# A change to a kernel

A Trainium2 kernel in raw Bass. Each change is traced through the code before it is run; then its result is given, and at the end why.

## The inputs

From the reference program:

~~~python
kernel_name = 'mk_macaron_d1_jaxref_r8_b28879'
_drawn_inputs = setup_inputs
def setup_inputs(seed: int=0):
    np.random.seed(seed)
    _w = jnp.asarray
    def _L0_attn_setup():
        import jax, jax.numpy as jnp
        import numpy as np
        D_MODEL = 256
        D_HEAD = 128
        N_HEADS = 16
        D_LATENT = 64
        B = 2
        S = 256
        key = jax.random.key(seed)
        ks = jax.random.split(key, 6)
        sc = 0.02
        return {'x': jax.random.normal(ks[0], (B, S, D_MODEL), jnp.float32), 'W_down': jax.random.normal(ks[1], (D_LATENT, D_MODEL), jnp.float32) * sc, 'W_uk': jax.random.normal(ks[2], (N_HEADS * D_HEAD, D_LATENT), jnp.float32) * sc, 'W_uv': jax.random.normal(ks[3], (N_HEADS * D_HEAD, D_LATENT), jnp.float32) * sc, 'W_q': jax.random.normal(ks[4], (N_HEADS * D_HEAD, D_MODEL), jnp.float32) * sc, 'W_o': jax.random.normal(ks[5], (D_MODEL, N_HEADS * D_HEAD), jnp.float32) * sc}
    _L0_attn_in = _L0_attn_setup()
    def _L0_ffn_setup():
        import jax, jax.numpy as jnp
        import numpy as np
        import math
        NUM_EXPERTS = 12
        TOP_K = 2
        CAP_FACTOR = 1.25
        key = jax.random.key(seed)
        k0, k1, k2, k3, k4 = jax.random.split(key, 5)
        B, S, H, F = (4, 512, 256, 32)
        hidden_states = jax.random.normal(k0, (B, S, H), jnp.float32)
        gate_w = jax.random.normal(k1, (NUM_EXPERTS, H), jnp.float32) * 0.02
        w1 = jax.random.normal(k2, (NUM_EXPERTS, F, H), jnp.float32) * 0.02
        w2 = jax.random.normal(k3, (NUM_EXPERTS, H, F), jnp.float32) * 0.02
        w3 = jax.random.normal(k4, (NUM_EXPERTS, F, H), jnp.float32) * 0.02
        return dict(hidden_states=hidden_states, gate_w=gate_w, w1=w1, w2=w2, w3=w3)
    _L0_ffn_in = _L0_ffn_setup()
    _d = {'L0_attn_x': _L0_attn_in['x'], 'L0_attn_W_down': _L0_attn_in['W_down'], 'L0_attn_W_uk': _L0_attn_in['W_uk'], 'L0_attn_W_uv': _L0_attn_in['W_uv'], 'L0_attn_W_q': _L0_attn_in['W_q'], 'L0_attn_W_o': _L0_attn_in['W_o'], 'L0_ffn_gate_w': _L0_ffn_in['gate_w'], 'L0_ffn_w1': _L0_ffn_in['w1'], 'L0_ffn_w2': _L0_ffn_in['w2'], 'L0_ffn_w3': _L0_ffn_in['w3']}
    _x0 = _d['L0_attn_x']
    _d['L0_attn_x'] = jax.random.normal(jax.random.fold_in(jax.random.key(seed), 1), (2, 512, 256), dtype=_x0.dtype)
    del _x0
    return _d
def setup_inputs(seed=0):
    import zlib
    import numpy as np
    out = dict(_drawn_inputs(seed))
    spreads = {}
    factors = {'L0_attn_W_down': 7.206,
     'L0_attn_W_uk': 8.0,
     'L0_attn_W_uv': 6.324,
     'L0_attn_W_q': 8.0,
     'L0_attn_W_o': 6.436,
     'L0_ffn_gate_w': 8.0,
     'L0_ffn_w1': 8.0,
     'L0_ffn_w2': 8.0,
     'L0_ffn_w3': 8.0}
    for name, (base, spread) in spreads.items():
        noise = np.random.default_rng([zlib.crc32(name.encode()), seed]).standard_normal(out[name].shape)
        drawn = base * np.exp(spread * noise) if base else spread * noise
        out[name] = jnp.asarray(drawn.astype(out[name].dtype))
    for name, factor in factors.items():
        out[name] = (out[name] * factor).astype(out[name].dtype)
    return out
~~~

## The kernel

This version passes the check below. Parts that the changes do not touch are left out, as marked.

~~~python
import concourse.bass as bass
from concourse import mybir
from contextlib import ExitStack
def bass_macaron_moe_mla_moe(
    nc: bass.Bass,
    x_in: bass.AP,
    W_down: bass.AP,
    W_uk: bass.AP,
    W_uv: bass.AP,
    W_q: bass.AP,
    W_o: bass.AP,
    gate_w: bass.AP,
    w1: bass.AP,
    w2: bass.AP,
    w3: bass.AP,
    out: bass.AP,
):
    F32 = mybir.dt.float32
    BF16 = mybir.dt.bfloat16
    FP16 = mybir.dt.float16
    I32 = mybir.dt.int32
    ALU = mybir.AluOpType
    ACT = mybir.ActivationFunctionType
    AX = mybir.AxisListType
    P = 128
    B, SEQ, D = x_in.shape
    T = B * SEQ
    NB = T // P
    SB = SEQ // P
    DC = D // P
    HALF = T // 2
    HB = HALF // P
    E, F, _ = w1.shape
    EF = E * F
    FC = EF // P
    EPC = P // F
    CAP = -(-T * 5 // (E * 4))
    LAT = W_down.shape[0]
    H = W_uk.shape[0] // P
    NP = H // 2
    SCALE = 1.0 / float(P) ** 0.5
    EPS = 1e-5
    HUGE = 1.5e38
    FAR = 3.4e38
    HEAD_UNITS = [[(0, 2, 0), (0, 0, 3 * P)], [(0, 3, 0)], [(0, 1, 0), (1, 1, 2 * P)],
                  [(1, 2, 0), (1, 0, 3 * P)], [(1, 3, 0)]]
    HU = len(HEAD_UNITS)
    UNITS = 2 * HU
    LAST_UNIT = [2, 4]
    SCORE_BANK = [0, 1, 7, 2, 0, 1, 2, 0, 1, 7]
    HELD_BY = [-3, -2, -1, -4, 0, 1, 3, 4, 5, None]
    Y_BANK = [0, 1, 2, 3, 4, 6, 0, 1]
    XT_BANK = [[6, 7], [4, 7]]
    M_BANK = [4, 5, 4, 5]
    N_BANK = [7, 6, 5, 3]
    LAT_BANK = [2, 1]
    FIRST_QUERY_BANK = [4, 0]
    OUT_BANK = [2, 0, 1, 7, 3, 2, 5, 4]
    x_d = x_in.rearrange("b s d -> (b s) d").rearrange("(n p) d -> p n d", p=P)
    out_d = out.rearrange("b s d -> (b s) d").rearrange("(n p) d -> p n d", p=P)
    ctx = ExitStack()
    with ctx:
        def sb(name, shape, dt):
            return ctx.enter_context(nc.sbuf_tensor(name, shape, dt))
        def sem(name):
            return ctx.enter_context(nc.semaphore(name))
        ident = sb("ident", [P, P], F32)
        identb = sb("identb", [P, P], BF16)
        tri = sb("tri", [P, P], BF16)
        onesb = sb("onesb", [P, P], BF16)
        maskneg = sb("maskneg", [P, SB * P], BF16)
        rank_i = sb("rank_i", [P, NB, E], I32)
        rank = sb("rank", [P, NB, E], F32)
        sel = sb("sel", [P, FC, P], BF16)
        X = sb("X", [P, NB, D], F32)
        xn = sb("xn", [P, NB, D], F32)
        xT = sb("xT", [P, DC, HALF], F32)
        xT_hi = sb("xT_hi", [P, DC, T], FP16)
        xT_lo = sb("xT_lo", [P, DC, T], FP16)
        st = sb("st", [P, NB, 6], F32)
        mv = sb("mv", [P, NB, 2], F32)
# ... lines 82 to 90 left out
        def within_cT(size, dt):
            at = taken[0]
            taken[0] += size * (2 if dt == F32 else 1)
            assert taken[0] <= NP * 2 * NB * P
            piece = cT_flat[:, at:taken[0]]
            return piece.bitcast(F32) if dt == F32 else piece
        hT_hi = within_cT(FC * T, BF16).rearrange("p (j t) -> p j t", j=FC)
# ... lines 98 to 138 left out
        Mq = [sb("Mq_hi", [P, DC, H, LAT], BF16), sb("Mq_lo", [P, DC, H, LAT], BF16)]
# ... lines 140 to 149 left out
        craw = sb("craw", [P, B, SB, LAT + 1], F32)
        cst = sb("cst", [P, B, SB, LAT], F32)
        bank = [ctx.enter_context(nc.psum_tensor(f"bank{i}", [P, 512], F32)) for i in range(8)]
# ... lines 153 to 199 left out
        n_lo = sem("n_lo")
# ... lines 201 to 204 left out
        u_ps = sem("u_ps")
        u_hi = sem("u_hi")
        u_lo = sem("u_lo")
# ... lines 208 to 210 left out
        prob_ready = sem("prob_ready")
# ... lines 212 to 214 left out
        ctx_ps = sem("ctx_ps")
        rsum_ready = sem("rsum_ready")
        ctx_free = sem("ctx_free")
        cst_ready = sem("cst_ready")
        chi_ready = sem("chi_ready")
        clo_ready = sem("clo_ready")
        chi_last = sem("chi_last")
        clo_last = sem("clo_last")
        cT_early = sem("cT_early")
# ... lines 224 to 229 left out
        def weight_splits():
            for n, wT in enumerate((w1T, w3T)):
                for c in range(DC):
                    yield bank[2 * n + c][:, 0:EF], [t[:, c, :] for t in wT]
            yield bank[4][:, 0:2 * D], [t[:, 0:2, :].rearrange("p j d -> p (j d)") for t in w2T]
            yield bank[5][:, 0:D], [t[:, 2, :] for t in w2T]
            src = bank[5][:, D:D + DC * LAT].rearrange("p (c l) -> p c l", c=DC)
            yield src.unsqueeze(2).to_broadcast([P, DC, 2, LAT]), [t[:, :, :, :] for t in wdT]
        N_W = 2 * DC + 3
        GATE_AT = D + DC * LAT
        def turned_lat(part):
            return bank[6][:, :].bitcast(BF16).rearrange("p (n r l) -> p n r l", n=NB, r=2)[:, :, part, :]
        def tokens(t):
            return slice(t * HALF, (t + 1) * HALF)
        def blk(n):
            return slice(n * P, (n + 1) * P)
        def beyond(i, j):
            return isinstance(i, int) and i * UNITS + j >= NP * UNITS
        @block.sync
        def _(sp):
# ... lines 250 to 265 left out
            def transpose_context(i, first, until, done):
                for part, c in enumerate((c_hi, c_lo)):
                    sp.dma_start_transpose(cT[:, i, part, first:until, :],
                                           c[:, i, first:until, :].rearrange("p n c -> p (n c)")).then_inc(done, 16)
            for i in range(NP):
                for t in range(2):
                    sp.wait_ge(u_lo, i * 2 + (t + 1))
                    for side in range(2):
                        for part in range(2):
                            sp.dma_start(uc[LAT * part:LAT * (part + 1), i * 2 + side:i * 2 + side + 1, tokens(t)],
                                         stage[LAT * side:LAT * (side + 1), part:part + 1, tokens(t)]).then_inc(u_moved[t], 16)
                if i >= 2:
                    sp.wait_ge(clo_ready, B + 2 * B * (i - 1))
                    transpose_context(i - 2, 0, NB, cT_early)
            sp.wait_ge(clo_ready, B + 2 * B * (NP - 1))
            transpose_context(NP - 2, 0, NB, cT_mid)
            for b in range(B):
                sp.wait_ge(clo_ready, B + 2 * B * (NP - 1) + b + 1)
                sp.wait_ge(clo_last, b + 1)
                transpose_context(NP - 1, SB * b, SB * (b + 1), cT_last[b])
# ... lines 286 to 290 left out
        def _(pool):
# ... lines 292 to 316 left out
            def wo_low(c, part):
                pool.wait_ge(wo_hi, 2 * c + part // 2 + 1)
                cols = slice(part * (H * P // 4), (part + 1) * (H * P // 4))
                nc.gpsimd.tensor_tensor(wo_hl[1][:, c, cols], wo[:, c, cols], wo_hl[0][:, c, cols], ALU.subtract).then_inc(wo_lo, 1)
# ... lines 321 to 361 left out
            pool.wait_ge(n_hi, 4)
            def divide_context(i, side):
                for b in range(B):
                    of_head = slice(LAT * side, LAT * (side + 1))
                    pool.wait_ge(rsum_ready, i * (2 * B) + (side * B + b + 1))
                    pool.wait_ge(ctx_free, i * (2 * B) + (side * B + B + b + 1))
                    nc.gpsimd.tensor_tensor(cst[:, b, :, :], craw[:, b, :, 0:LAT],
                                            rsum[:, b, :].unsqueeze(2).to_broadcast([P, SB, LAT]), ALU.mult).then_inc(cst_ready, 1)
                    pool.wait_ge(cst_ready, i * (2 * B) + (side * B + b + 1))
                    hi, lo = (c[:, bass.ds(i, 1), SB * b:SB * (b + 1), of_head].rearrange("p i n l -> p (i n) l") for c in (c_hi, c_lo))
                    nc.gpsimd.tensor_copy(hi, cst[:, b, :, :]).then_inc(chi_ready, 1)
                    pool.wait_ge(chi_ready, i * (2 * B) + (side * B + b + 1))
                    nc.gpsimd.tensor_tensor(lo, cst[:, b, :, :], hi, ALU.subtract).then_inc(clo_ready, 1)
            with pool.Fori(0, NP - 1) as i:
                for side in range(2):
# ... lines 377 to 380 left out
        def _(act):
            act.dma_start(X[:, HB // 2:HB, :], x_d[:, HB // 2:HB, :]).then_inc(ld["x0"], 16)
            act.dma_start(w1n[:, :, :], w1.rearrange("e f d -> (e f) d").rearrange("(j p) d -> p j d", p=P)).then_inc(ld["w1"], 16)
            act.dma_start(X[:, HB:NB, :], x_d[:, HB:NB, :]).then_inc(ld["x1"], 16)
            def layernorm_std(i, t):
                act.wait_ge(var_ready[i], t + 1)
                half = slice(t * HB, (t + 1) * HB)
                nc.scalar.activation(std[:, half], ve[:, half], ACT.Sqrt).then_inc(std_ready[i], 1)
            def wo_high(c, half):
                act.wait_ge(ld[f"wo{c}"], 16)
                cols = slice(half * (H * P // 2), (half + 1) * (H * P // 2))
                nc.scalar.copy(wo_hl[0][:, c, cols], wo[:, c, cols]).then_inc(wo_hi, 1)
            def split_xT(L, t):
                for c in range(DC):
                    act.wait_ge(xT_ps[2 * L], DC * t + c + 1)
                    nc.scalar.copy(xT_hi[:, c, tokens(t)], bank[XT_BANK[t][c]][:, :]).then_inc(xThi_ready[2 * L], 1)
                if t == 0:
                    for c in range(DC):
                        nc.scalar.copy(xT[:, c, :], bank[XT_BANK[0][c]][:, :]).then_inc(xT_32[L], 1)
            def ffn(L):
                def copy_h1(s):
                    act.wait_ge(h_ps[L], s + 1)
                    if s >= 2:
                        act.wait_ge(z_ready[L], s - 1)
                    nc.scalar.copy(h1c[:, s % 2, :], bank[2 * (s % 2)][:, :]).then_inc(h1_ready[L], 1)
                def silu(s):
                    t, j = divmod(s, FC)
                    act.wait_ge(z_ready[L], s + 1)
                    nc.scalar.activation(g[:, j, tokens(t)], g[:, j, tokens(t)], ACT.Silu).then_inc(silu_ready[L], 1)
                def split_h(s):
                    t, j = divmod(s, FC)
                    act.wait_ge(hw_ready[L], s + 1)
                    nc.scalar.copy(hT_hi[:, j, tokens(t)], g[:, j, tokens(t)]).then_inc(hThi_ready[L], 1)
                copy_h1(0)
                if L == 0:
# ... lines 416 to 420 left out
                if L == 0:
                    wo_high(0, 1)
                act.wait_ge(dlt_ready[L], 1)
                nc.scalar.activation(share[:, 0, :], dlt[:, :], ACT.Tanh, scale=-0.5)
                nc.scalar.activation(share[:, 1, :], dlt[:, :], ACT.Tanh, scale=0.5).then_inc(share_ready[L], 1)
# ... lines 426 to 443 left out
            layernorm_std(0, 0)
            for k, (src, dst) in enumerate(weight_splits()):
                act.wait_ge(w_ps, N_W if k >= N_W - 2 else k + 1)
                nc.scalar.copy(dst[0], src).then_inc(w_hi, 1)
                if k == 2 * DC - 1:
                    split_xT(0, 0)
                    layernorm_std(0, 1)
            ffn(0)
            act.wait_ge(ld["wuv"], 16)
            nc.scalar.copy(wuv_hl[0][:, :, :], wuv[:, :, :]).then_inc(wuv_hi, 1)
            layernorm_std(1, 0)
            def split_fold(k):
                act.wait_ge(m_ps, k + 1)
                hg, c = divmod(k, DC)
                nc.scalar.activation(Mq[0][:, c, 8 * hg:8 * hg + 8, :].rearrange("p h l -> p (h l)"), bank[M_BANK[k]][:, :],
                                     ACT.Copy, scale=SCALE).then_inc(m_hi, 1)
            def split_tokens(k):
                t, c = divmod(k, DC)
                act.wait_ge(xT_ps[1], k + 1)
                nc.scalar.copy(xT_hi[:, c, tokens(t)], bank[k][:, :]).then_inc(xThi_ready[1], 1)
            def split_W_q(half):
                heads = slice(H // 4 * half, H // 4 * (half + 1))
                nc.scalar.copy(wq_hl[0][:, heads, :], wq[:, H // 2:H, :][:, heads, :]).then_inc(wq_hi, 1)
            split_fold(0)
            layernorm_std(1, 1)
            nc.scalar.activation(warm[:, :], ident[:, 0:1], ACT.Exp)
            act.wait_ge(woT_ready, 16 * 2 * DC)
            act.wait_ge(ld["wq"], 16)
            split_fold(1)
            for k in range(DC):
                split_tokens(k)
            split_W_q(0)
            def split_N(k):
                act.wait_ge(n_ps, k + 1)
                nc.scalar.copy(Nv[0][:, 2 * k:2 * k + 2, :].rearrange("p h d -> p (h d)"), bank[N_BANK[k]][:, :]).then_inc(n_hi, 1)
            def split_queries(i, t):
                if not isinstance(i, int):
                    act.wait_ge(u_moved[t], i * 64)
                act.wait_ge(u_ps, i * 2 + (t + 1))
                nc.scalar.copy(stage[:, 0, tokens(t)], bank[FIRST_QUERY_BANK[t] if isinstance(i, int) and i == 0 else 7][:, :]).then_inc(u_hi, 1)
            def exponent(i, j):
                u = j % UNITS
                act.wait_ge(max_ready, i * UNITS + (j + 1))
                for n, (b, q, at) in enumerate(HEAD_UNITS[u % HU]):
                    cols = slice(at, at + P * (q + 1))
                    last = nc.scalar.activation(prob[:, u % 2, cols], bank[SCORE_BANK[u]][:, cols], ACT.Exp,
                                                bias=nmax[:, u, n:n + 1], scale=-1.0)
                last.then_inc(prob_ready, 1)
            def split(i, j):
                act.wait_ge(pT_ps, i * UNITS + (j + 1))
                nc.scalar.copy(pT_hi[:, j % 2, :], bank[3 + j % 2][:, :]).then_inc(pThi_ready, 1)
            def take_second_context(i, side):
                src = bank[6][:, 0:SB * (LAT + 1)].rearrange("p (q l) -> p q l", q=SB)
                act.wait_ge(clo_ready, i * (2 * B) + (side * B + B))
                act.wait_ge(ctx_ps, i * (2 * B) + (side * B + B))
                nc.scalar.copy(craw[:, 1, :, :], src).then_inc(ctx_free, 1)
            def attention_step(i, j, queries=True):
                side, unit = divmod(j - 1, HU)
                if not beyond(i, j + 3):
                    exponent(i, j + 3)
                if j and unit == LAST_UNIT[1]:
                    take_second_context(i, side)
                if queries and j in (1, 3):
                    split_queries(i + 1, j // 2)
                if not beyond(i, j + 2):
                    split(i, j + 2)
            def split_latents(t):
                act.wait_ge(lat_ps, t + 1)
                nc.scalar.copy(latT_hi[:, tokens(t)], bank[LAT_BANK[t]][:, :]).then_inc(lat_hi, 1)
            split_N(0)
            for k in range(DC, 2 * DC):
                split_tokens(k)
            split_N(1)
            split_W_q(1)
            act.wait_ge(ld["wuk"], 16)
            nc.scalar.copy(wuk_hl[0], wuk[:, H // 2:H, :]).then_inc(wq_hi, 1)
            split_N(2)
            split_queries(0, 0)
            split_latents(0)
            split_queries(0, 1)
            split_latents(1)
            split_N(3)
            split_fold(2)
            exponent(0, 0)
            exponent(0, 1)
            split_fold(3)
            split(0, 0)
            exponent(0, 2)
            split(0, 1)
            attention_step(0, 0)
            with act.Fori(0, NP - 1) as i:
                for j in range(1, UNITS + 1):
                    attention_step(i, j)
            for j in range(1, UNITS - 2):
                attention_step(NP - 1, j, queries=False)
            def split_last_context(b):
                act.wait_ge(ctx_free, (H - 1) * B + B + b + 1)
                nc.scalar.copy(c_hi[:, NP - 1, SB * b:SB * (b + 1), LAT:2 * LAT], cst[:, b, :, :]).then_inc(chi_last, 1)
            split_last_context(0)
            split_last_context(1)
            layernorm_std(2, 0)
            split_xT(1, 0)
            layernorm_std(2, 1)
            ffn(1)
        @block.vector
        def _(dve):
            steps = [0]
            def link(ins):
                steps[0] += 1
                ins.then_inc(dve_step, 1)
                dve.wait_ge(dve_step, steps[0])
            def variances(i, t):
                half = range(HB * t, HB * (t + 1))
                if i == 0:
                    dve.wait_ge(ld[f"x{t}"], 16 * (2 - t))
                for n in half:
                    nc.vector.bn_stats(st[:, n, :], X[:, n, :]).then_inc(st_ready, 1)
                aggregate(i, t)
            def statistics(k, n, waited):
                dve.wait_ge(x_added[k], waited)
                nc.vector.bn_stats(st[:, bass.ds(n, 1), :].rearrange("p a s -> p (a s)"),
                                   X[:, bass.ds(n, 1), :].rearrange("p a d -> p (a d)")).then_inc(st_ready, 1)
            def aggregate(i, t):
                half = range(HB * t, HB * (t + 1))
                dve.wait_ge(st_ready, NB * i + HB * (t + 1))
                for n in half:
                    last = nc.vector.bn_aggr(mv[:, n, :], st[:, n, :])
                link(last)
                nc.vector.tensor_scalar_add(ve[:, HB * t:HB * (t + 1)], mv[:, HB * t:HB * (t + 1), 1], EPS).then_inc(var_ready[i], 1)
            def normalise_tokens(i, t):
                dve.wait_ge(std_ready[i], t + 1)
                link(nc.vector.reciprocal(rstd[:, HB * t:HB * (t + 1)], std[:, HB * t:HB * (t + 1)]))
                for n in range(HB * t, HB * (t + 1)):
                    nc.vector.tensor_scalar(xn[:, n, :], X[:, n, :], mv[:, n, 0:1], rstd[:, n:n + 1],
                                            ALU.subtract, ALU.mult).then_inc(xn_ready[i], 1)
            def split_xT(L):
                for c in range(DC):
                    dve.wait_ge(xThi_ready[2 * L], DC + c + 1)
                    nc.vector.tensor_tensor(xT_lo[:, c, tokens(1)], bank[XT_BANK[1][c]][:, :], xT_hi[:, c, tokens(1)],
                                            ALU.subtract).then_inc(xTlo_ready[2 * L], 1)
            def split_weights(ks):
                for k, (src, dst) in enumerate(weight_splits()):
                    if k in ks:
                        dve.wait_ge(w_hi, N_W if k >= N_W - 2 else k + 1)
                        nc.vector.tensor_tensor(dst[1], src, dst[0], ALU.subtract).then_inc(w_lo, 1)
            def over_experts(v):
                return v.unsqueeze(2).to_broadcast([P, NB, E])
            def choose(L, src, k):
                link(nc.vector.reduce_max(top[:, k, :], src, AX.X))
                link(nc.vector.tensor_tensor(eq[:, :, :], src, over_experts(top[:, k, :]), ALU.is_equal))
                link(nc.vector.tensor_tensor(tb[:, :, :], eq[:, :, :], rank[:, :, :], ALU.mult))
                link(nc.vector.reduce_max(tr[:, k, :], tb[:, :, :], AX.X))
                nc.vector.tensor_tensor(chosen[:, k, :, :], tb[:, :, :], over_experts(tr[:, k, :]),
                                        ALU.is_equal).then_inc(chosen_ready[L], 1)
                dve.wait_ge(chosen_ready[L], k + 1)
            def ffn(L):
                def product(s):
                    t, j = divmod(s, FC)
                    dve.wait_ge(h1_ready[L], s + 1)
                    nc.vector.tensor_tensor(g[:, j, tokens(t)], h1c[:, s % 2, :], bank[2 * (s % 2) + 1][:, :],
                                            ALU.mult).then_inc(z_ready[L], 1)
                def weigh(s):
                    t, j = divmod(s, FC)
                    dve.wait_ge(wexp_ps[L], s + 1)
                    dve.wait_ge(silu_ready[L], s + 1)
                    nc.vector.tensor_tensor(g[:, j, tokens(t)], g[:, j, tokens(t)], bank[5 + 2 * (s % 2)][:, :],
                                            ALU.mult).then_inc(hw_ready[L], 1)
                def split_h(s):
                    t, j = divmod(s, FC)
                    dve.wait_ge(hThi_ready[L], s + 1)
                    nc.vector.tensor_tensor(hT_lo[:, j, tokens(t)], g[:, j, tokens(t)], hT_hi[:, j, tokens(t)],
                                            ALU.subtract).then_inc(hTlo_dve[L], 1)
# ... lines 616 to 655 left out
                for n in range(NB):
                    dve.wait_ge(y_ps[L], n + 1)
                    nc.vector.tensor_tensor(X[:, n, :], X[:, n, :], bank[Y_BANK[n]][:, 0:D], ALU.add).then_inc(x_added[2 * L], 1)
                    if L == 0:
                        if n > 0:
                            statistics(0, n - 1, n)
                        if n == HB:
                            aggregate(1, 0)
            nc.vector.memset(rsum[:, :, :], 0.0).then_inc(ctx_free, B)
            nc.vector.memset(cst[:, :, :, :], 0.0).then_inc(clo_ready, B)
            variances(0, 0)
            normalise_tokens(0, 0)
# ... lines 668 to 679 left out
            def split_fold(k):
                dve.wait_ge(m_hi, k + 1)
                hg, c = divmod(k, DC)
                hi, lo = (m[:, c, 8 * hg:8 * hg + 8, :].rearrange("p h l -> p (h l)") for m in Mq)
                nc.vector.scalar_tensor_tensor(out=lo, in0=bank[M_BANK[k]][:, :], scalar=SCALE, in1=hi,
                                               op0=ALU.mult, op1=ALU.subtract).then_inc(m_lo, 1)
            def split_tokens(k):
                t, c = divmod(k, DC)
                dve.wait_ge(xThi_ready[1], k + 1)
                nc.vector.tensor_tensor(xT_lo[:, c, tokens(t)], bank[k][:, :], xT_hi[:, c, tokens(t)],
                                        ALU.subtract).then_inc(xTlo_ready[1], 1)
# ... lines 691 to 694 left out
            def split_N(k):
                dve.wait_ge(n_hi, k + 1)
                hi, lo = (m[:, 2 * k:2 * k + 2, :].rearrange("p h d -> p (h d)") for m in Nv)
                nc.vector.tensor_tensor(lo, bank[N_BANK[k]][:, :], hi, ALU.subtract).then_inc(n_lo, 1)
            def split_queries(i, t):
                dve.wait_ge(u_hi, i * 2 + (t + 1))
                nc.vector.tensor_tensor(stage[:, 1, tokens(t)], bank[FIRST_QUERY_BANK[t] if isinstance(i, int) and i == 0 else 7][:, :], stage[:, 0, tokens(t)],
                                        ALU.subtract).then_inc(u_lo, 1)
            def row_max(i, j):
                u = j % UNITS
                dve.wait_ge(const_step, 2)
                dve.wait_ge(s_ps, i * UNITS + (j + 1))
                parts = HEAD_UNITS[u % HU]
                src = bank[SCORE_BANK[u]]
                for n, (b, q, at) in enumerate(parts):
                    last = nc.vector.tensor_tensor_reduce(
                        out=src[:, at:at + P * (q + 1)], in0=src[:, at:at + P * (q + 1)], in1=maskneg[:, SEQ - P * (q + 1):SEQ],
                        scale=-1.0, scalar=FAR, op0=ALU.add, op1=ALU.min, accum_out=nmax[:, u, n:n + 1])
                last.then_inc(max_ready, 1)
            def split(i, j):
                dve.wait_ge(pThi_ready, i * UNITS + (j + 1))
                nc.vector.tensor_tensor(pT_lo[:, j % 2, :], bank[3 + j % 2][:, :], pT_hi[:, j % 2, :],
                                        ALU.subtract).then_inc(pTlo_ready, 1)
            def take_context(i, side, b):
                src = bank[5 + b][:, 0:SB * (LAT + 1)].rearrange("p (q l) -> p q l", q=SB)
                dve.wait_ge(clo_ready, i * (2 * B) + (side * B + 1 + b))
                dve.wait_ge(ctx_ps, i * (2 * B) + (side * B + b + 1))
                nc.vector.tensor_copy(craw[:, b, :, :], src).then_inc(ctx_free, 1)
            def invert_sums(i, side):
                dve.wait_ge(ctx_free, i * (2 * B) + (side * B + 2 * B))
                nc.vector.reciprocal(rsum[:, :, :], craw[:, :, :, LAT]).then_inc(rsum_ready, B)
            def normalise_last(b):
                src = bank[5 + b][:, 0:SB * (LAT + 1)].rearrange("p (q l) -> p q l", q=SB)
                dve.wait_ge(clo_ready, (H - 1) * B + 1 + b)
                dve.wait_ge(ctx_ps, (H - 1) * B + b + 1)
                nc.vector.reciprocal(rsum[:, b, :], src[:, :, LAT]).then_inc(rsum_ready, 1)
                dve.wait_ge(rsum_ready, (H - 1) * B + b + 1)
                nc.vector.tensor_tensor(cst[:, b, :, :], src[:, :, 0:LAT],
                                        rsum[:, b, :].unsqueeze(2).to_broadcast([P, SB, LAT]), ALU.mult).then_inc(ctx_free, 1)
            def attention_step(i, j, queries=True):
                side, unit = divmod(j - 1, HU)
                if j and unit == LAST_UNIT[0]:
                    take_context(i, side, 0)
                if not beyond(i, j + 1):
                    split(i, j + 1)
                if not beyond(i, j + 4):
                    row_max(i, j + 4)
                if queries and j in (1, 3):
                    split_queries(i + 1, j // 2)
                if j and unit == LAST_UNIT[-1]:
                    invert_sums(i, side)
            def split_latents(t):
                dve.wait_ge(lat_hi, t + 1)
                nc.vector.tensor_tensor(latT_lo[:, tokens(t)], bank[LAT_BANK[t]][:, :], latT_hi[:, tokens(t)],
                                        ALU.subtract).then_inc(lat_lo, 1)
            for k in range(2):
                split_N(k)
            split_queries(0, 0)
            split_N(2)
            split_latents(0)
            split_queries(0, 1)
            split_latents(1)
            split_N(3)
            split_fold(2)
            row_max(0, 0)
            row_max(0, 1)
            dve.wait_ge(lat_ps, 3)
            for part in range(2):
                last = nc.vector.tensor_copy(lat[:, :, part * (LAT + 1):part * (LAT + 1) + LAT], turned_lat(part))
            last.then_inc(lat_ready, 1)
            split_fold(3)
            row_max(0, 2)
            split(0, 0)
            row_max(0, 3)
            attention_step(0, 0)
            for i in range(NP - 1):
                for j in range(1, UNITS + 1):
                    attention_step(i, j)
            for j in range(1, UNITS - 2):
                attention_step(NP - 1, j, queries=False)
            def split_last_context(b):
                dve.wait_ge(chi_last, b + 1)
                hi, lo = (c[:, NP - 1, SB * b:SB * (b + 1), LAT:2 * LAT] for c in (c_hi, c_lo))
                nc.vector.tensor_tensor(lo, cst[:, b, :, :], hi, ALU.subtract).then_inc(clo_last, 1)
            def add_attention(n):
                dve.wait_ge(attn_ps, n + 1)
                nc.vector.tensor_tensor(X[:, n, :], X[:, n, :], bank[OUT_BANK[n]][:, 0:D], ALU.add).then_inc(x_added[1], 1)
            normalise_last(0)
            split(NP - 1, UNITS - 1)
            split_last_context(0)
            normalise_last(1)
            split_last_context(1)
            for n in range(NB):
                add_attention(n)
                statistics(1, n, n + 1)
# ... lines 790 to 798 left out
        def _(pe):
            mm = nc.tensor.matmul
            def split_product(dst, left, right, K, start=True, stop=True):
                terms = [(0, 0, k) for k in range(K)] + [(0, 1, k) for k in range(K)] + [(1, 0, k) for k in range(K)]
                for n, (a, b, k) in enumerate(terms):
                    last = mm(dst, left(k)[a], right(k)[b], start=start and n == 0, stop=stop and n == len(terms) - 1)
                return last
            def transpose_xn(i, t, banks):
                pe.wait_ge(xn_ready[i], HB * (t + 1))
                for c in range(DC):
                    for n in range(HB):
                        last = nc.tensor.transpose(bank[banks[c]][:, blk(n)], xn[:, HB * t + n, blk(c)], ident[:, :])
                    last.then_inc(xT_ps[i], 1)
# ... lines 812 to 826 left out
            def ffn(L):
                HIDDEN = [(0, n, w, k) for n in range(2) for w in range(2) for k in range(DC)]
                HI = len(HIDDEN)
# ... lines 830 to 850 left out
                def spread(s):
                    t, j = divmod(s, FC)
                    if s >= 2:
                        pe.wait_ge(hw_ready[L], s - 1)
                    mm(bank[5 + 2 * (s % 2)][:, :], sel[:, j, :], wgtT[:, tokens(t)], start=True, stop=True).then_inc(wexp_ps[L], 1)
                def logits(n):
                    if n % HB == 0:
# ... lines 858 to 870 left out
                def second_half():
                    if L == 0:
                        pe.wait_ge(w_lo, 2 * DC + 1)
                    else:
                        pe.wait_ge(x_added[1], NB)
                    pe.wait_ge(xT_32[L], DC)
                    transpose_xn(2 * L, 1, XT_BANK[1])
                FIRST, SECOND = (slice(k * NB * E, (k + 1) * NB * E) for k in range(2))
                def rank_within(k, start, stop):
                    pe.wait_ge(chosen_ready[L], k + 1)
                    dst = bank[5][:, (FIRST, SECOND)[k]]
                    picks = chosen[:, k, :, :].rearrange("p n e -> p (n e)")
                    mm(dst, tri[:, :], picks, start=start, stop=False)
                    for n in range(1, NB):
                        last = mm(dst[:, n * E:NB * E], onesb[:, :], picks[:, 0:(NB - n) * E], start=False, stop=stop and n == NB - 1)
                    return last
                def positions_of_first():
                    pe.wait_ge(chosen_ready[L], 1)
                    blank = wgt_hl[:, 0:3, P // 2:P]
                    mm(bank[5][:, 0:2 * NB * E].rearrange("p (n c) -> p n c", n=3), tri[:, :], blank, start=True, stop=False)
                    rank_within(0, False, False)
                    for n in range(NB):
                        mm(bank[5][:, SECOND].rearrange("p (n e) -> p n e", n=NB), onesb[:, :],
                           chosen[:, 0, n, :].unsqueeze(1).to_broadcast([P, NB, E]), start=False, stop=False)
                def positions():
                    rank_within(1, False, True).then_inc(pos_ps[L], 1)
                def transpose_weights():
                    pe.wait_ge(wgt_ready[L], 1)
                    for n in range(NB):
                        last = nc.tensor.transpose(bank[6][:, :].bitcast(BF16)[:, blk(n)], wgt_hl[:, n, :], identb[:, :])
                    last.then_inc(wgtT_ps[L], 1)
# ... lines 902 to 945 left out
            for _ in range(12):
                mm(bank[7][:, :], onesb[:, :], onesb[:, :].unsqueeze(1).to_broadcast([P, 512 // P, P]), start=True, stop=True)
            pe.wait_ge(const_step, 2)
            for n, (wn, key) in enumerate(((w1n, "w1"), (w3n, "w3"))):
# ... lines 950 to 958 left out
            def fold_W_q(k):
                hg, c = divmod(k, DC)
                if hg == 0 and M_BANK[k] in Y_BANK:
                    pe.wait_ge(x_added[0], Y_BANK.index(M_BANK[k]) + 1)
                for h in range(8):
                    dst = bank[M_BANK[k]][:, LAT * h:LAT * (h + 1)]
                    if hg == 0:
                        last = mm(dst, wq[:, h, blk(c)], wuk[:, h, :], start=True, stop=True)
                    else:
                        last = split_product(dst, lambda _: [w[:, h, blk(c)] for w in wq_hl], lambda _: [w[:, h, :] for w in wuk_hl], 1)
                last.then_inc(m_ps, 1)
            for k in range(2):
                fold_W_q(k)
            pe.wait_ge(x_added[0], NB)
            def fold_W_o(k):
                for h in range(4):
                    side = h % 2
                    last = split_product(bank[N_BANK[k]][LAT * side:LAT * (side + 1), D * (h // 2):D * (h // 2 + 1)],
                                         lambda _: [w[:, 4 * k + h, :] for w in wuv_hl],
                                         lambda _: [w[:, 4 * k + h, :] for w in woT], 1)
                last.then_inc(n_ps, 1)
            def queries(i, t):
                first = isinstance(i, int) and i == 0
                if not first:
                    pe.wait_ge(u_lo, i * 2 + t)
                split_product(bank[FIRST_QUERY_BANK[t] if first else 7][:, :],
                              lambda k: [m[:, k, bass.ds(i * 2, 2), :].rearrange("p h l -> p (h l)") for m in Mq],
                              lambda k: [xT_hi[:, k, tokens(t)], xT_lo[:, k, tokens(t)]], DC).then_inc(u_ps, 1)
            def scores(i, j):
                u = j % UNITS
                first_use = {0: 0, 2: 1}
                if u in first_use:
                    pe.wait_ge(u_moved[first_use[u]], i * 64 + 64 * (j // UNITS + 1))
                if HELD_BY[u] is None:
                    if not (isinstance(i, int) and i == NP - 1):
                        pe.wait_ge(u_lo, i * 2 + 4)
                else:
                    held = HELD_BY[u] + j - u
                    if not (isinstance(i, int) and i * UNITS + held < 0):
                        pe.wait_ge(prob_ready, i * UNITS + (held + 1))
                dst = bank[SCORE_BANK[u]]
                for n, (b, q, at) in enumerate(HEAD_UNITS[u % HU]):
                    cols = slice(at, at + P * (q + 1))
                    keys = slice(SEQ * b, SEQ * b + P * (q + 1))
                    queries_of = uc[:, i * 2 + j // HU, SEQ * b + P * q:SEQ * b + P * (q + 1)]
                    mm(dst[:, cols], queries_of, latT_hi[:, keys], start=True, stop=False)
                    last = mm(dst[:, cols], queries_of, latT_lo[:, keys], start=False, stop=True)
                last.then_inc(s_ps, 1)
            def transposes(i, j):
                pe.wait_ge(prob_ready, i * UNITS + (j + 1))
                if not (isinstance(i, int) and i == 0 and j < 2):
                    pe.wait_ge(pTlo_ready, i * UNITS + (j - 1))
                for k in range(SB):
                    last = nc.tensor.transpose(bank[3 + j % 2][:, blk(k)], prob[:, j % 2, blk(k)], ident[:, :])
                last.then_inc(pT_ps, 1)
            def context(i, j):
                unit = j % HU
                if unit == 0 or unit == 2:
                    pe.wait_ge(ctx_free, i * (2 * B) + (j // HU * B + unit // 2 + 1))
                pe.wait_ge(pTlo_ready, i * UNITS + (j + 1))
                for b, q, at in HEAD_UNITS[unit]:
                    dst = bank[5 + b][:, q * (LAT + 1):(q + 1) * (LAT + 1)]
                    for k in range(q + 1):
                        n = SB * b + k
                        p_hi, p_lo = (p[:, j % 2, at + P * k:at + P * (k + 1)] for p in (pT_hi, pT_lo))
                        mm(dst, p_hi, lat[:, n, 0:LAT + 1], start=(k == 0), stop=False)
                        mm(dst[:, 0:LAT], p_hi, lat[:, n, LAT + 1:2 * LAT + 1], start=False, stop=False)
                        last = mm(dst, p_lo, lat[:, n, 0:LAT + 1], start=False, stop=(k == q))
                if unit in LAST_UNIT:
                    last.then_inc(ctx_ps, 1)
            def attention_step(i, j, with_queries=True):
                if with_queries and j in (1, 3):
                    queries(i + 1, j // 2)
                if not beyond(i, j + 4):
                    scores(i, j + 4)
                context(i, j)
                if not beyond(i, j + 2):
                    transposes(i, j + 2)
            pe.wait_ge(wuv_lo, 1)
            pe.wait_ge(woT_ready, 16 * 2 * DC)
            def latents(t):
                split_product(bank[LAT_BANK[t]][:, :],
                              lambda k: [w[:, k, :, :].rearrange("p r l -> p (r l)") for w in wdT],
                              lambda k: [xT_hi[:, k, tokens(t)], xT_lo[:, k, tokens(t)]], DC).then_inc(lat_ps, 1)
            fold_W_o(0)
            transpose_xn(1, 0, [0, 1])
            fold_W_o(1)
            transpose_xn(1, 1, [2, 3])
            pe.wait_ge(m_lo, 2)
            fold_W_o(2)
            pe.wait_ge(xTlo_ready[1], DC)
            queries(0, 0)
            pe.wait_ge(xTlo_ready[1], 2 * DC)
            latents(0)
            queries(0, 1)
            latents(1)
            fold_W_o(3)
            pe.wait_ge(wq_lo, 1)
            pe.wait_ge(u_lo, 1)
            fold_W_q(2)
            pe.wait_ge(n_lo, 2)
            pe.wait_ge(lat_lo, 2)
            for n in range(NB):
                for part, latT in enumerate((latT_hi, latT_lo)):
                    last = nc.tensor.transpose(turned_lat(part)[:, n, :], latT[0:LAT, blk(n)], identb[0:LAT, 0:LAT])
            last.then_inc(lat_ps, 1)
            pe.wait_ge(u_lo, 2)
            for j in range(2):
                scores(0, j)
            pe.wait_ge(n_lo, 3)
            fold_W_q(3)
            pe.wait_ge(n_lo, 4)
            transposes(0, 0)
            scores(0, 2)
            pe.wait_ge(m_lo, 3)
            transposes(0, 1)
            scores(0, 3)
            pe.wait_ge(lat_ready, 1)
            pe.wait_ge(m_lo, 4)
            attention_step(0, 0)
            with pe.Fori(0, NP - 1) as i:
                for j in range(1, UNITS + 1):
                    attention_step(i, j)
            TERMS = [(0, 0), (0, 1), (1, 0)]
            def project(n, first, until):
                for i in range(first, until):
                    for part, w in TERMS:
                        last = mm(bank[OUT_BANK[n]][:, 0:D], cT[:, i, part, n, :], Nv[w][:, i, :],
                                  start=(i == 0 and (part, w) == TERMS[0]), stop=(i == NP - 1 and (part, w) == TERMS[-1]))
                if until == NP:
                    last.then_inc(attn_ps, 1)
            ahead = {UNITS - 4: (0, 2), UNITS - 3: (2, 3), UNITS - 2: (3, 4), UNITS - 1: (4, NP - 2)}
            for j in range(1, UNITS):
                if j == min(ahead):
                    pe.wait_ge(cT_early, 16 * 2 * (NP - 2))
                if j in ahead:
                    project(0, *ahead[j])
                attention_step(NP - 1, j, with_queries=False)
            for n in range(1, HB):
                project(n, 0, NP - 2)
            pe.wait_ge(cT_mid, 16 * 2)
            pe.wait_ge(cT_last[0], 16 * 2)
            for n in range(HB):
                project(n, NP - 2, NP)
            pe.wait_ge(cT_last[1], 16 * 2)
            for n in range(HB, NB):
                if n == NB - 1:
                    transpose_xn(2, 0, XT_BANK[0])
                if n == HB + 1:
                    pe.wait_ge(x_added[1], 1)
                project(n, 0, NP)
            pe.wait_ge(x_added[1], NB - 1)
            ffn(1)
_INS = ['L0_attn_x', 'L0_attn_W_down', 'L0_attn_W_uk', 'L0_attn_W_uv', 'L0_attn_W_q', 'L0_attn_W_o',
        'L0_ffn_gate_w', 'L0_ffn_w1', 'L0_ffn_w2', 'L0_ffn_w3']
_OUTS = [((2, 512, 256), 'float32')]
def kernel(**inputs):
    import numpy as _np
    import concourse.bacc as _bacc
    from concourse import mybir as _mybir
    from concourse.bass_utils import run_bass_kernel_spmd as _run
    nc = _bacc.Bacc("TRN2", target_bir_lowering=False, num_devices=1)
    arrays, args = {}, []
    for name in _INS:
        a = _np.ascontiguousarray(inputs[name])
        arrays[f"in_{name}_dram"] = a
        args.append(nc.dram_tensor(f"in_{name}_dram", a.shape, _mybir.dt.from_np(a.dtype), kind="ExternalInput").ap())
    for i, (shape, dtype) in enumerate(_OUTS):
        dt = _mybir.dt.from_np(_np.dtype(dtype))
        args.append(nc.dram_tensor(f"out_{i}_dram", shape, dt, kind="ExternalOutput").ap())
# ... lines 1129 to 1133 left out
~~~

## The check

Each version is built for the chip and then run in the instruction-level simulator with its race detector on. The run must end, and the outputs must be finite and agree with the reference within bounds. A version can fail by a data race, a semaphore race, a deadlock, NaN or inf, wrong values, a read of memory that it has not written, or a refusal by the build. The simulator fills memory that was never written with NaN and refuses most reads of bytes that still belong to an earlier tile.

## Change 1, to the kernel above

~~~diff
--- before.py
+++ after.py
@@ -47,8 +47,9 @@
     HU = len(HEAD_UNITS)
     UNITS = 2 * HU
     LAST_UNIT = [2, 4]
-    SCORE_BANK = [0, 1, 7, 2, 0, 1, 2, 0, 1, 7]
-    HELD_BY = [-3, -2, -1, -4, 0, 1, 3, 4, 5, None]
+    SCORE_BANK = [0, 1, 2, 0, 1, 2, 0, 1, 2, 7]
+    HELD_BY = [-4, -3, -2, 0, 1, 2, 3, 4, 5, None]
+    QUERY_STEPS = [[7, 8, 9], [1, 2, 3]]
     Y_BANK = [0, 1, 2, 3, 4, 6, 0, 1]
     XT_BANK = [[6, 7], [4, 7]]
     M_BANK = [4, 5, 4, 5]
@@ -477,7 +478,7 @@
                 act.wait_ge(n_ps, k + 1)
                 nc.scalar.copy(Nv[0][:, 2 * k:2 * k + 2, :].rearrange("p h d -> p (h d)"), bank[N_BANK[k]][:, :]).then_inc(n_hi, 1)
             def split_queries(i, t):
-                if not isinstance(i, int):
+                if not (isinstance(i, int) and i == 0):
                     act.wait_ge(u_moved[t], i * 64)
                 act.wait_ge(u_ps, i * 2 + (t + 1))
                 nc.scalar.copy(stage[:, 0, tokens(t)], bank[FIRST_QUERY_BANK[t] if isinstance(i, int) and i == 0 else 7][:, :]).then_inc(u_hi, 1)
@@ -492,19 +493,13 @@
             def split(i, j):
                 act.wait_ge(pT_ps, i * UNITS + (j + 1))
                 nc.scalar.copy(pT_hi[:, j % 2, :], bank[3 + j % 2][:, :]).then_inc(pThi_ready, 1)
-            def take_second_context(i, side):
-                src = bank[6][:, 0:SB * (LAT + 1)].rearrange("p (q l) -> p q l", q=SB)
-                act.wait_ge(clo_ready, i * (2 * B) + (side * B + B))
-                act.wait_ge(ctx_ps, i * (2 * B) + (side * B + B))
-                nc.scalar.copy(craw[:, 1, :, :], src).then_inc(ctx_free, 1)
-            def attention_step(i, j, queries=True):
-                side, unit = divmod(j - 1, HU)
+            def attention_step(i, j, queries=True, following=True):
                 if not beyond(i, j + 3):
                     exponent(i, j + 3)
-                if j and unit == LAST_UNIT[1]:
-                    take_second_context(i, side)
-                if queries and j in (1, 3):
-                    split_queries(i + 1, j // 2)
+                if following and j == QUERY_STEPS[0][-1]:
+                    split_queries(i + 2, 0)
+                if queries and j == QUERY_STEPS[1][-1]:
+                    split_queries(i + 1, 1)
                 if not beyond(i, j + 2):
                     split(i, j + 2)
             def split_latents(t):
@@ -530,12 +525,15 @@
             split(0, 0)
             exponent(0, 2)
             split(0, 1)
+            split_queries(1, 0)
             attention_step(0, 0)
-            with act.Fori(0, NP - 1) as i:
+            with act.Fori(0, NP - 2) as i:
                 for j in range(1, UNITS + 1):
                     attention_step(i, j)
+            for j in range(1, UNITS + 1):
+                attention_step(NP - 2, j, following=False)
             for j in range(1, UNITS - 2):
-                attention_step(NP - 1, j, queries=False)
+                attention_step(NP - 1, j, queries=False, following=False)
             def split_last_context(b):
                 act.wait_ge(ctx_free, (H - 1) * B + B + b + 1)
                 nc.scalar.copy(c_hi[:, NP - 1, SB * b:SB * (b + 1), LAT:2 * LAT], cst[:, b, :, :]).then_inc(chi_last, 1)
@@ -731,16 +729,18 @@
                 dve.wait_ge(rsum_ready, (H - 1) * B + b + 1)
                 nc.vector.tensor_tensor(cst[:, b, :, :], src[:, :, 0:LAT],
                                         rsum[:, b, :].unsqueeze(2).to_broadcast([P, SB, LAT]), ALU.mult).then_inc(ctx_free, 1)
-            def attention_step(i, j, queries=True):
+            def attention_step(i, j, queries=True, following=True):
                 side, unit = divmod(j - 1, HU)
-                if j and unit == LAST_UNIT[0]:
-                    take_context(i, side, 0)
+                if j and unit in LAST_UNIT:
+                    take_context(i, side, LAST_UNIT.index(unit))
                 if not beyond(i, j + 1):
                     split(i, j + 1)
                 if not beyond(i, j + 4):
                     row_max(i, j + 4)
-                if queries and j in (1, 3):
-                    split_queries(i + 1, j // 2)
+                if following and j == QUERY_STEPS[0][-1]:
+                    split_queries(i + 2, 0)
+                if queries and j == QUERY_STEPS[1][-1]:
+                    split_queries(i + 1, 1)
                 if j and unit == LAST_UNIT[-1]:
                     invert_sums(i, side)
             def split_latents(t):
@@ -766,12 +766,13 @@
             row_max(0, 2)
             split(0, 0)
             row_max(0, 3)
+            split_queries(1, 0)
             attention_step(0, 0)
             for i in range(NP - 1):
                 for j in range(1, UNITS + 1):
-                    attention_step(i, j)
+                    attention_step(i, j, following=i + 2 < NP)
             for j in range(1, UNITS - 2):
-                attention_step(NP - 1, j, queries=False)
+                attention_step(NP - 1, j, queries=False, following=False)
             def split_last_context(b):
                 dve.wait_ge(chi_last, b + 1)
                 hi, lo = (c[:, NP - 1, SB * b:SB * (b + 1), LAT:2 * LAT] for c in (c_hi, c_lo))
@@ -980,10 +981,21 @@
             def queries(i, t):
                 first = isinstance(i, int) and i == 0
                 if not first:
-                    pe.wait_ge(u_lo, i * 2 + t)
+                    pe.wait_ge(n_lo, 4)
                 split_product(bank[FIRST_QUERY_BANK[t] if first else 7][:, :],
                               lambda k: [m[:, k, bass.ds(i * 2, 2), :].rearrange("p h l -> p (h l)") for m in Mq],
                               lambda k: [xT_hi[:, k, tokens(t)], xT_lo[:, k, tokens(t)]], DC).then_inc(u_ps, 1)
+            def query_piece(i, t, piece):
+                if t:
+                    pe.wait_ge(u_lo, i * 2 + 1)
+                elif piece == 0:
+                    pe.wait_ge(prob_ready, (i - 1) * UNITS)
+                m, x = ((0, 0), (0, 1), (1, 0))[piece]
+                for k in range(DC):
+                    last = mm(bank[7][:, :], Mq[m][:, k, bass.ds(i * 2, 2), :].rearrange("p h l -> p (h l)"),
+                              (xT_hi, xT_lo)[x][:, k, tokens(t)], start=(piece == 0 and k == 0), stop=(piece == 2 and k == DC - 1))
+                if piece == 2:
+                    last.then_inc(u_ps, 1)
             def scores(i, j):
                 u = j % UNITS
                 first_use = {0: 0, 2: 1}
@@ -1026,11 +1038,13 @@
                         last = mm(dst, p_lo, lat[:, n, 0:LAT + 1], start=False, stop=(k == q))
                 if unit in LAST_UNIT:
                     last.then_inc(ctx_ps, 1)
-            def attention_step(i, j, with_queries=True):
-                if with_queries and j in (1, 3):
-                    queries(i + 1, j // 2)
+            def attention_step(i, j, with_queries=True, following=True):
                 if not beyond(i, j + 4):
                     scores(i, j + 4)
+                if following and j in QUERY_STEPS[0]:
+                    query_piece(i + 2, 0, QUERY_STEPS[0].index(j))
+                if with_queries and j in QUERY_STEPS[1]:
+                    query_piece(i + 1, 1, QUERY_STEPS[1].index(j))
                 context(i, j)
                 if not beyond(i, j + 2):
                     transposes(i, j + 2)
@@ -1075,10 +1089,13 @@
             scores(0, 3)
             pe.wait_ge(lat_ready, 1)
             pe.wait_ge(m_lo, 4)
+            queries(1, 0)
             attention_step(0, 0)
-            with pe.Fori(0, NP - 1) as i:
+            with pe.Fori(0, NP - 2) as i:
                 for j in range(1, UNITS + 1):
                     attention_step(i, j)
+            for j in range(1, UNITS + 1):
+                attention_step(NP - 2, j, following=False)
             TERMS = [(0, 0), (0, 1), (1, 0)]
             def project(n, first, until):
                 for i in range(first, until):
@@ -1093,7 +1110,7 @@
                     pe.wait_ge(cT_early, 16 * 2 * (NP - 2))
                 if j in ahead:
                     project(0, *ahead[j])
-                attention_step(NP - 1, j, with_queries=False)
+                attention_step(NP - 1, j, with_queries=False, following=False)
             for n in range(1, HB):
                 project(n, 0, NP - 2)
             pe.wait_ge(cT_mid, 16 * 2)
~~~

### Trace

1. The diff, in order.
   - Constants: `SCORE_BANK` becomes `[0,1,2,0,1,2,0,1,2,7]`, `HELD_BY` is renumbered, and `QUERY_STEPS` is new. `OUT_BANK` is unchanged.
   - ACT: `split_queries` now waits `u_moved` for int i≥1. `take_second_context` (bank 6, `craw[:,1]`, `ctx_free`) is removed. Query splits move to steps 9 and 3. `split_queries(1,0)` comes before step 0. The Fori is shortened to NP-2 and pair NP-2 is peeled.
   - DVE: `take_context` runs at both `LAST_UNIT` entries (banks 5 and 6). Query splits move likewise.
   - PE: `queries(1,0)` waits `n_lo` 4. `query_piece` writes bank 7 at steps 7–9 and 1–3. Scores come before query pieces. The last pairs are peeled.

2. Sizes: NP=8, UNITS=10, HU=5, B=2, SB=4, NB=8, D=256.

3. Does the new `HELD_BY` name the last holder of each score bank? Bank 0 holds units 0, 3, 6; bank 1 holds 1, 4, 7; bank 2 holds 2, 5, 8. Unit 10 follows 6 (-4), 11 follows 7 (-3), 12 follows 8 (-2), and units 3..8 follow 0..5. All match. Unit 9 is alone in bank 7 among scores. For unit 13 at PE step 9, held = 0+10 = 10, so the wait is `prob_ready` 10i+11, which ACT step 7 supplies.

4. First trips. `scores(0,2)` now enters bank 2, which `latents(0)` used; `pe.wait_ge(lat_lo, 2)` comes earlier. `scores(0,3)` enters bank 0 and waits `prob_ready` 1. `queries(1,0)` writes bank 7, last used by N_BANK[0]; `n_lo` 4 covers its DVE read, which followed the ACT read through `n_hi`. Closed.

5. Bank 7 in the loop. `query_piece(i+1,1)` at steps 1–3 waits `u_lo` 2i+3, the split of (i+1,0). At i=0 that is 3, supplied by `split_queries(1,0)`. `scores(i,9)` at step 5 waits `u_lo` 2i+4, the split of (i+1,1). `query_piece(i+2,0)` at step 7 waits `prob_ready` (i+1)*10, which includes unit 9. ACT produces that in step 6, whose inputs are scores from PE step 5. For i=5, the last Fori trip, the target is pair 7. Pair 6 peeled computes only (7,1).

6. Could the pieces deadlock? ACT step 9 and DVE step 9 split (i+2,0) after PE step 9 issues piece 2. ACT's `u_moved[0]` value is (i+2)*64, already met by PE's `scores(i,10)` wait at step 6. PE step 1 of the next pair then waits for DVE step 9, which needs `row_max` unit 13 from PE step 9 and transposes unit 10 from PE step 8. No cycle appears.

7. Stage and `u_moved`. The DMAs of pair k, t=0 finish before stage is rewritten: ACT waits `u_moved[t]` k*64 before writing pair k. `scores` unit 10 waits (i+2)*64 before (i+2,0) is even computed, so increments of two pairs never mix. The Trainium skill's DMA page warns that two DMAs in flight on one semaphore blur an intermediate wait; here each wait asks for the full total of everything issued. SP at pair k also waits `clo_ready` for contexts up to pair k-2, finished earlier.

8. Removed ACT block. Its waits were `clo_ready` and `ctx_ps`; `take_context(i, side, 1)` asks for 4i+2*side+2 on both, the same values. `bank[5 + b]` gives bank 6. `ctx_free` is now raised on DVE alone, b=0 at unit 2 and b=1 at unit 4. `invert_sums` waits 4i+2*side+4 afterwards. In pair 7, steps 1–7 include j=3 and j=5, so both takes of side 0 occur. Side 1 goes to `normalise_last`. Closed.

9. The score banks also meet the output projection in the last pair. `OUT_BANK[0]` is 2, and `ahead` is {6:(0,2), 7:(2,3), 8:(3,4), 9:(4,6)}. So before `attention_step(7,6)` PE issues `project(0, 0, 2)` into `bank[2][:, 0:256]` with `start` true. Which score unit last filled bank 2? Before the change it was unit 6; now it is unit 8, scored at PE step 4. Its parts, `HEAD_UNITS[3]` = (1,2,0),(1,0,384), fill columns 0–511 and overlap the projection.

10. Is the reading of unit 8 ordered before that write? `row_max(7,8)` reads and rewrites bank 2 at DVE step 4, and `exponent(7,8)` reads it at ACT step 5, raising `prob_ready` to 79. PE waits up to the projection are:
   - Step 4: `scores(7,8)` waits `prob_ready` 76, `context(7,4)` waits `pTlo_ready` 75, and `transposes(7,6)` waits `prob_ready` 77 and `pTlo_ready` 75.
   - Step 5: `scores(7,9)` has `HELD_BY` None and i == NP-1, so no wait. `context(7,5)` waits `ctx_free` 31 (the DVE take at step 3) and `pTlo_ready` 76. `transposes(7,7)` waits `prob_ready` 78 and `pTlo_ready` 76.
   - At j == 6: `cT_early` 192.

11. Do any of these imply 79? `prob_ready` 78 is the exponent of unit 7. `pTlo_ready` 76 is DVE's `split(7,5)` in step 4, which stands before `row_max(7,8)` in the same step. `cT_early` counts transposed contexts of pairs 0..5 and says nothing of unit 8 of pair 7. Nothing orders `row_max(7,8)` or `exponent(7,8)` before the projection.

12. Did the old table close this? Unit 6 needed `prob_ready` 77, and `transposes(7,7)` waits 78. That cover is lost with unit 8. The Trainium skill's PSUM page says two engines on one bank and quadrant must be kept apart by semaphore, reads included. Here the overlap is even on the same columns, and an early projection would replace scores and have `row_max` rewrite partial sums.

13. Other output banks: bank 0 (unit 6), bank 1 (unit 7) and bank 7 (unit 9) are projected after step 9, when `transposes(7,9)` has waited `prob_ready` 80. Those are ordered. The left-out ffn lines do not bear on this.

14. Weighing: attention loops, waits and stage traffic hold, with no deadlock found. The missing order in bank 2 at the last pair's step 6 exists on every build, and a race detector should report PE's projection against DVE's or ACT's access of unit 8. Wrong values could follow, but the race would be met first. The forecast is a data race.

Verdict before the run: it fails with a data race (chance of passing: 5 in 100).

### Result

The version failed with a data race.

~~~text
PsumBankConflict: PSUM bank conflict (core 0): PE WRITE(bank2) and the earlier DVE WRITE(bank2) both use PSUM bank 2, partitions 0-31, and nothing orders them: the earlier instruction is DVE instruction #514 and engine PE is only synchronized with DVE instructions through #511.
Prior Instruction I-1585 : DVE TENSOR_TENSOR_REDUCE_ADD_MIN out=[dt.float32@bank2_set+384:[[512, 128], [1, 128]], dt.float32@nmax_set+17:[[20, 128], [1, 1]]] in=[dt.float32@bank2_set+384:[[512, 128], [1, 128]], dt.bfloat16@maskneg_set+384:[[512, 128], [1, 128]], 340000000000000000000000000000000000000, -1] isa_opcode=174 verify=True op_name=TENSOR_TENSOR_REDUCE_ADD_MIN rd1_en=True subdim=0 shape=CustomDveShape.TTSS imm2=0.0 row=1 perf_max=0 stateful=False 
Current Instruction I-3167 :  PE Matmult wait:S[cT_early]>=192 out=[dt.float32@bank2_set:[[512, 128], [1, 256]]] in=[dt.bfloat16@Nv_hi_set:[[2048, 128], [1, 256]], dt.bfloat16@cT_set:[[16384, 128], [1, 128]]] start_tensor_calc=True stop_tensor_calc=False tile_size=(128, 128) tile_position=(0, 0) 
~~~

## Trying a fix

Steps 9 to 12 found this. PE's matmul into `bank2` waiting `cT_early` 192 is the start of `project(0, 0, 2)`; DVE #514, at column 384 and `nmax` 17, is the second part of `row_max(7,8)`. Output 0 needs a bank already released: bank 0, with output 1 taking bank 2.

~~~diff
--- before.py
+++ after.py
@@ -57,5 +57,5 @@
     LAT_BANK = [2, 1]
     FIRST_QUERY_BANK = [4, 0]
-    OUT_BANK = [2, 0, 1, 7, 3, 2, 5, 4]
+    OUT_BANK = [0, 2, 1, 7, 3, 0, 5, 4]
     x_d = x_in.rearrange("b s d -> (b s) d").rearrange("(n p) d -> p n d", p=P)
     out_d = out.rearrange("b s d -> (b s) d").rearrange("(n p) d -> p n d", p=P)
~~~

Bank 0 last holds unit 6, whose `prob_ready` 77 PE waits for in step 4, and no later scores enter it. Output 1 enters bank 2 after the wait for `prob_ready` 80. Output 5 reuses bank 0 behind the existing wait `x_added[1]` 1, and `ffn(1)` still waits for seven additions. The risk is a second fault hidden in the moved query pieces or left-out lines; the traced waits cover them, so passing is likely. Chance of passing: 90 in 100.

The patched version passed the check.

The run confirms that the swap of banks 0 and 2 for outputs 0 and 1, with output 5 following to bank 0, passes with the rest of change 1 in place; the patched version was not run on a chip. It cures the fault. No wait is added, and the early projection and the moved query pieces stay, so the patch gives up nothing.

## Why change 1 failed

The deciding rule is on the Trainium skill's PSUM page: accesses by two engines to one bank and quadrant must be ordered, even at disjoint columns. Before the change unit 6 was the last in bank 2, and the wait for `prob_ready` 77 in `transposes(7, 6)` already protected the early projection. A chip is exposed to a collision, or to overwritten scores, since unit 8's first part covers columns 0–383.

The trace in hindsight. The forecast was right. Steps 9 to 11 decided it and hold: unit 8 as the new last holder of bank 2, then every PE wait before `project(0, 0, 2)` recounted, none reaching `prob_ready` 79.

The patched version keeps the query pieces, the moved `take_context` and the `u_moved` waits, so for this check the result bears out steps 3 to 8. It also bears out the reasoning of step 13, which spoke of banks 0, 1 and 7: bank 2, when projected only after the loop, is ordered in the same way. The trace named no second fault, and none showed. No deciding step rested on left-out lines.

To carry over. When a change permutes which PSUM bank each score unit uses, recompute the last holder of every bank and check that the next stage reusing it, here the projection started early through `OUT_BANK[0]`, is ordered after every read and write of that holder by the other engines. `row_max` both reads and rewrites its bank, and the message reports its write.
